# A change to a kernel

A Trainium2 kernel in Tile. Each change is traced through the code before it is run; then its result is given, and at the end why.

## The inputs

The reference program's inputs, by name, type and shape:

~~~text
L0_attn_x: float32 [2, 1024, 512]
L0_attn_ln_gamma: float32 [512]
L0_attn_ln_beta: float32 [512]
L0_attn_W_in: float32 [512, 8]
L0_attn_b_in: float32 [8]
L0_attn_decay_logit: float32 [8]
L0_attn_W_out: float32 [8, 512]
L0_attn_b_out: float32 [512]
L0_attn_D_skip: float32 [512]
L0_attn_W_down: float32 [512, 8]
L0_attn_b_down: float32 [8]
L0_attn_W_up: float32 [8, 512]
L0_attn_b_up: float32 [512]
L0_ffn_W1: float32 [2048, 512]
L0_ffn_W2: float32 [512, 2048]
L0_ffn_W3: float32 [2048, 512]
L1_attn_W_qkv: float32 [1536, 512]
L1_attn_b_qkv: float32 [1536]
L1_attn_W_out: float32 [512, 512]
L1_attn_b_out: float32 [512]
L1_ffn_w_gate: float32 [512, 2048]
L1_ffn_w_up: float32 [512, 2048]
L1_ffn_w_down: float32 [2048, 512]
~~~

## The kernel

This version passes the check below.

~~~python
import math
from contextlib import ExitStack
import concourse.bass as bass
import concourse.tile as tile
from concourse import mybir
from concourse.masks import make_identity
from concourse._compat import with_exitstack
F32 = mybir.dt.float32
BF16 = mybir.dt.bfloat16
AF = mybir.ActivationFunctionType
ALU = mybir.AluOpType
PSUM = bass.MemoryType.PSUM
P = 128
B, S, D = 2, 1024, 512
N = B * S
TT = 512
NTT = N // TT
NJ = TT // P
KC = D // P
HID = 2048
G = 4
GW = HID // G
NC = HID // P
R = 8
NH, HD = 16, 32
HG = NH * HD // P
QT = S // P
EPS = 1e-5
MASKED = -1e30
@with_exitstack
def two_layers(ctx: ExitStack, tc: tile.TileContext, t: dict, out: bass.AP):
    nc = tc.nc
    cst = ctx.enter_context(tc.tile_pool(name="cst", bufs=1))
    res = ctx.enter_context(tc.tile_pool(name="res", bufs=1))
    wp = ctx.enter_context(tc.tile_pool(name="wp", bufs=1))
    sm = ctx.enter_context(tc.tile_pool(name="sm", bufs=3))
    ps = ctx.enter_context(tc.tile_pool(name="ps", bufs=2, space=PSUM))
    def ps_wide(name):
        return ps.tile([P, 2, 512], F32, tag="wide", name=name, bufs=3)
    def ps_out(name):
        return ps.tile([P, 512], F32, tag="out", name=name, bufs=2)
    def ps_tr(name):
        return ps.tile([P, 4, P], F32, tag="wide", name=name, bufs=3)
    x1 = [res.tile([P, NJ, D], F32, tag=f"x1_{i}", name=f"x1_{i}") for i in range(NTT)]
    def load_x(i):
        nc.sync.dma_start(
            out=x1[i], in_=t["x"][i * TT : (i + 1) * TT, :].rearrange("(j p) d -> p j d", p=P)
        )
    def load_cols(w, g, tag, pool=wp):
        sb = pool.tile([P, KC, GW], F32, tag=tag, name=f"{tag}_{w}_{g}", bufs=1)
        nc.sync.dma_start(
            out=sb,
            in_=t[w][:, g * GW : (g + 1) * GW].rearrange("(k p) h -> p k h", p=P),
        )
        return sb
    load_x(0)
    w1 = {0: load_cols("W1T", 0, "wA")}
    w3 = {0: load_cols("W3T", 0, "wB")}
    load_x(1)
    ident = cst.tile([P, P], F32, name="ident")
    make_identity(nc, ident)
    mhalf = cst.tile([P, 4], F32, name="mhalf")
    nc.gpsimd.memset(mhalf, -0.5)
    bqk = cst.tile([P, 2 * HG], F32, name="bqk")
    nc.scalar.dma_start(out=bqk, in_=t["bqk"])
    def rstd_of(mv, n, name):
        ve = sm.tile([P, 4], F32, tag="ve", name=f"ve_{name}")
        nc.vector.tensor_scalar_add(ve[:, :n], mv[:, :n, 1], EPS)
        rs = sm.tile([P, 4], F32, tag="rs", name=f"rs_{name}")
        nc.gpsimd.tensor_tensor(rs[:, :n], ve[:, :n], mhalf[:, :n], ALU.pow)
        return rs
    def normalize(dst, src, n, name):
        st = sm.tile([P, 4, 6], F32, tag="st", name=f"st_{name}")
        mv = sm.tile([P, 4, 2], F32, tag="mv", name=f"mv_{name}")
        for j in range(n):
            nc.vector.bn_stats(st[:, j, :], src[:, j, :])
            nc.vector.bn_aggr(mv[:, j, :], st[:, j, :])
        rs = rstd_of(mv, n, name)
        for j in range(n):
            nc.vector.tensor_scalar(
                dst[:, j, :], src[:, j, :], mv[:, j, 0:1], rs[:, j : j + 1],
                ALU.subtract, ALU.mult,
            )
    def transpose_rows(dst, src, n, j0, name):
        for j in range(n):
            pt = ps_tr(f"pt_{name}_{j}")
            for k in range(KC):
                nc.tensor.transpose(pt[:, k, :], src[:, j, k * P : (k + 1) * P], ident)
            d = dst[:, :, (j0 + j) * P : (j0 + j + 1) * P]
            if j % 2:
                nc.scalar.copy(d, pt)
            else:
                nc.vector.tensor_copy(d, pt)
    def gate_up(h, wa, wb, xt, c, name):
        gu = ps_wide(f"gu_{name}_{c}")
        for half, w in ((0, wa), (1, wb)):
            for k in range(KC):
                nc.tensor.matmul(
                    gu[:, half, :], w[:, k, c * P : (c + 1) * P], xt[:, k, :],
                    start=(k == 0), stop=(k == KC - 1),
                )
        nc.scalar.activation(h[:, c, :], gu[:, 0, :], AF.Silu)
        nc.vector.tensor_mul(h[:, c, :], h[:, c, :], gu[:, 1, :])
    def down(h, wd, i, name, store=False):
        for j in range(NJ):
            po = ps_out(f"po_{name}_{j}")
            for c in range(4):
                nc.tensor.matmul(
                    po, h[:, c, j * P : (j + 1) * P], wd[c],
                    start=(c == 0), stop=(c == 3),
                )
            nc.vector.tensor_add(x1[i][:, j, :], x1[i][:, j, :], po)
            if store:
                r = i * TT + j * P
                nc.sync.dma_start(out=out[r : r + P, :], in_=x1[i][:, j, :])
    xt = {}
    with tc.tile_pool(name="a", bufs=1) as a:
        def bcast(name, pool=a):
            sb = pool.tile([P, D], F32, name=f"{name}_bc")
            nc.scalar.dma_start(out=sb, in_=t[name].partition_broadcast(P))
            return sb
        def per_row(name):
            sb = a.tile([R, 1], F32, name=f"{name}_sb")
            nc.scalar.dma_start(out=sb, in_=t[name])
            return sb
        def thin(name):
            sb = a.tile([P, KC, R], F32, name=f"{name}_sb")
            nc.scalar.dma_start(out=sb, in_=t[name])
            return sb
        def with_bias(w, b):
            sb = a.tile([R + 1, D], F32, name=f"{w}_aug")
            nc.scalar.dma_start(out=sb[:R, :], in_=t[w])
            nc.scalar.dma_start(out=sb[R : R + 1, :], in_=t[b])
            return sb
        gamma, beta, dskip = bcast("gamma"), bcast("beta"), bcast("dskip")
        w_in, w_down = thin("W_in"), thin("W_down")
        b_in, b_down, dlogit = per_row("b_in"), per_row("b_down"), per_row("decay")
        wo_aug, wup_aug = with_bias("W_out", "b_out"), with_bias("W_up", "b_up")
        decay = a.tile([R, 1], F32, name="decay_sig")
        nc.scalar.activation(decay, dlogit, AF.Sigmoid)
        had = ident
        step = 1
        while step < P:
            nxt = a.tile([P, P], F32, tag="had", name=f"had{step}", bufs=2)
            v0 = had.rearrange("p (n two h) -> p n two h", two=2, h=step)
            v1 = nxt.rearrange("p (n two h) -> p n two h", two=2, h=step)
            nc.vector.tensor_add(v1[:, :, 0, :], v0[:, :, 0, :], v0[:, :, 1, :])
            nc.vector.tensor_sub(v1[:, :, 1, :], v0[:, :, 0, :], v0[:, :, 1, :])
            had = nxt
            step *= 2
        w2h = res.tile([P, NC, D], F32, tag="big", name="w2h")
        def fwht_w2(q):
            cols = slice(q * P, (q + 1) * P)
            raw = a.tile([P, NC, P], F32, tag="hid", name=f"w2raw_{q}", bufs=2)
            nc.scalar.dma_start(
                out=raw, in_=t["W2T"][:, cols].rearrange("(c p) d -> p c d", p=P)
            )
            bufs = [
                a.tile([P, NC, P], F32, tag=tag, name=f"w2{tag}_{q}") for tag in ("xp", "y")
            ]
            for k in range(2):
                pw = ps_wide(f"pw_{q}_{k}")
                for m in range(2):
                    c = 8 * k + 4 * m
                    nc.tensor.matmul(
                        pw[:, m, :], had, raw[:, c : c + 4, :], start=True, stop=True
                    )
                nc.scalar.activation(
                    bufs[0][:, 8 * k : 8 * k + 8, :].rearrange("p c d -> p (c d)"),
                    pw.rearrange("p m d -> p (m d)"), AF.Copy, scale=1.0 / math.sqrt(HID),
                )
            src = bufs[0]
            for n, step in enumerate((1, 2, 4, 8)):
                dst = w2h[:, :, cols] if n == 3 else bufs[(n + 1) % 2]
                v0 = src.rearrange("p (n two h) d -> p n two h d", two=2, h=step)
                v1 = dst.rearrange("p (n two h) d -> p n two h d", two=2, h=step)
                nc.vector.tensor_add(v1[:, :, 0], v0[:, :, 0], v0[:, :, 1])
                nc.vector.tensor_sub(v1[:, :, 1], v0[:, :, 0], v0[:, :, 1])
                src = dst
        xn = {}
        def ln_in(i):
            xn[i] = a.tile([P, NJ, D], F32, tag="xn", name=f"xn_{i}", bufs=2)
            normalize(xn[i], x1[i], NJ, f"a{i}")
            xt[i] = res.tile([P, KC, TT], F32, tag=f"xt_{i}", name=f"xt0_{i}")
            transpose_rows(xt[i], xn[i], NJ, 0, f"a{i}")
        def affine(v):
            nc.gpsimd.tensor_mul(v, v, gamma.unsqueeze(1).to_broadcast([P, NJ, D]))
            nc.gpsimd.tensor_add(v, v, beta.unsqueeze(1).to_broadcast([P, NJ, D]))
        def rank8(w, src, name):
            srct = a.tile([P, KC, TT], F32, tag="srct", name=f"srct_{name}")
            transpose_rows(srct, src, NJ, 0, name)
            pu = ps_tr(f"pu_{name}").rearrange("p k c -> p (k c)")
            for k in range(KC):
                nc.tensor.matmul(
                    pu[:R, :], w[:, k, :], srct[:, k, :], start=(k == 0), stop=(k == KC - 1)
                )
            return pu
        def expand(y, ht, w, name):
            for j in range(NJ):
                pe = ps_tr(f"pe_{name}_{j}").rearrange("p k c -> p (k c)")
                nc.tensor.matmul(pe, ht[:, j * P : (j + 1) * P], w, start=True, stop=True)
                nc.vector.tensor_add(y[:, j, :], y[:, j, :], pe)
        scan = {}
        def branch(i):
            xp = a.tile([P, NJ, D], F32, tag="xp", name=f"xp_{i}")
            normalize(xp, xn[i], NJ, f"b{i}")
            affine(xp)
            pu = rank8(w_in, xp, f"u{i}")
            u = a.tile([R, TT], F32, tag="u", name=f"u_{i}")
            nc.scalar.activation(u, pu[:R, :], AF.Identity, bias=b_in)
            ht = a.tile([R + 1, TT], F32, tag="ht", name=f"ht_{i}", bufs=2)
            nc.gpsimd.memset(ht, 1.0)
            first = (i * TT) % S == 0
            nc.vector.tensor_tensor_scan(
                ht[:R, :], decay.to_broadcast([R, TT]), u,
                0.0 if first else scan[i - 1][:R, TT - 1 : TT], ALU.mult, ALU.add,
            )
            scan[i] = ht
            y = a.tile([P, NJ, D], F32, tag="y", name=f"y_{i}")
            nc.gpsimd.tensor_mul(y, xp, dskip.unsqueeze(1).to_broadcast([P, NJ, D]))
            nc.gpsimd.tensor_add(y, y, xn[i])
            expand(y, ht, wo_aug, f"o{i}")
            yp = a.tile([P, NJ, D], F32, tag="xp", name=f"yp_{i}")
            normalize(yp, y, NJ, f"c{i}")
            affine(yp)
            pf = rank8(w_down, yp, f"f{i}")
            hf = a.tile([R + 1, TT], F32, tag="hf", name=f"hf_{i}")
            nc.gpsimd.memset(hf, 1.0)
            nc.scalar.activation(hf[:R, :], pf[:R, :], AF.Relu, bias=b_down)
            expand(y, hf, wup_aug, f"p{i}")
            nc.gpsimd.tensor_add(x1[i], x1[i], y)
        def hidden(g, i):
            h = a.tile([P, 4, TT], F32, tag="hid", name=f"h0_{g}_{i}", bufs=2)
            for c in range(4):
                gate_up(h, w1[g], w3[g], xt[i], c, f"a{g}_{i}")
            return h
        ln_in(0)
        ln_in(1)
        for q in range(4):
            fwht_w2(q)
        load_x(2)
        load_x(3)
        waiting = None
        for g in range(G):
            if g + 1 < G:
                pool = wp if g % 2 else a
                w1[g + 1] = load_cols("W1T", g + 1, "wA", pool)
                w3[g + 1] = load_cols("W3T", g + 1, "wB", pool)
            for i in range(NTT):
                h = hidden(g, i)
                if waiting is not None:
                    wh, wg, wi = waiting
                    down(wh, [w2h[:, 4 * wg + c, :] for c in range(4)], wi, f"a{wg}_{wi}")
                waiting = (h, g, i)
                if g == 0:
                    branch(i)
                    if i + 2 < NTT:
                        ln_in(i + 2)
        wh, wg, wi = waiting
        down(wh, [w2h[:, 4 * wg + c, :] for c in range(4)], wi, f"a{wg}_{wi}")
    wg1 = {0: load_cols("gate", 0, "wA")}
    wu1 = {0: load_cols("up", 0, "wB")}
    with tc.tile_pool(name="b", bufs=1, reuse_waits="tile") as b:
        wqk = {}
        def load_qk(hg):
            wqk[hg] = b.tile([P, KC, 2, P], F32, tag="wqk", name=f"wqk_{hg}", bufs=2)
            for m in range(2):
                nc.sync.dma_start(
                    out=wqk[hg][:, :, m, :],
                    in_=t["WqkvT"][:, m * D + hg * P : m * D + (hg + 1) * P].rearrange(
                        "(k p) c -> p k c", p=P
                    ),
                )
        load_qk(0)
        load_qk(1)
        wv = b.tile([P, KC, D], F32, tag="wvo", name="wv")
        nc.sync.dma_start(
            out=wv, in_=t["WqkvT"][:, 2 * D :].rearrange("(k p) c -> p k c", p=P)
        )
        bv = b.tile([P, HG], F32, name="bv_col")
        nc.scalar.dma_start(out=bv, in_=t["bv"])
        bo = b.tile([P, D], F32, name="bo_bc")
        nc.scalar.dma_start(out=bo, in_=t["bo"].partition_broadcast(P))
        wout = None
        mask = b.tile([P, P], F32, name="mask")
        nc.gpsimd.memset(mask, 0.0)
        nc.gpsimd.affine_select(
            out=mask, in_=mask, compare_op=ALU.is_ge, fill=MASKED,
            base=0, pattern=[[-1, P]], channel_multiplier=1,
        )
        identb = b.tile([P, P], BF16, name="identb")
        nc.vector.tensor_copy(identb, ident)
        onesb = b.tile([P, P], BF16, name="onesb")
        nc.gpsimd.memset(onesb, 1.0)
        ones = b.tile([P, HD], F32, name="ones")
        nc.gpsimd.memset(ones, 1.0)
        parts3 = [b.tile([P, QT, 4, HD], BF16, name=f"parts_{i}") for i in range(2)]
        for z in parts3:
            nc.gpsimd.memset(z, 0.0)
        for i in range(NTT):
            xt[i] = res.tile([P, KC, TT], F32, tag=f"xt_{i}", name=f"xt1_{i}")
            for m in range(2):
                z = b.tile([P, 2, D], F32, tag="pt", name=f"z_{i}_{m}", bufs=4)
                normalize(z, x1[i][:, 2 * m : 2 * m + 2, :], 2, f"d{i}_{m}")
                transpose_rows(xt[i], z, 2, 2 * m, f"d{i}_{m}")
            nc.gpsimd.tensor_add(x1[i], x1[i], bo.unsqueeze(1).to_broadcast([P, NJ, D]))
        att = res.tile([P, HG, N], F32, tag="big", name="att")
        units = [(bb, hg) for bb in range(B) for hg in range(HG)]
        qk, vals = {}, {}
        def project(u, m):
            bb, hg = units[u]
            sb = b.tile([P, S], F32, tag=f"qk{m}", name=f"qk{m}_{u}", bufs=3)
            pq = ps_wide(f"pq_{u}_{m}")
            for n in range(2):
                for k in range(KC):
                    nc.tensor.matmul(
                        pq[:, n, :], wqk[hg][:, k, m, :], xt[2 * bb + n][:, k, :],
                        start=(k == 0), stop=(k == KC - 1),
                    )
            nc.scalar.activation(
                sb, pq.rearrange("p n c -> p (n c)"), AF.Identity,
                bias=bqk[:, m * HG + hg : m * HG + hg + 1],
            )
            qk[u, m] = sb
        def values(bb, n, half):
            if half == 0:
                vals[bb, n] = b.tile([P, NJ, D], F32, tag="v", name=f"v_{bb}_{n}", bufs=3)
            pv = ps_wide(f"pv_{bb}_{n}_{half}")
            for j in range(2):
                c = (2 * half + j) * P
                for k in range(KC):
                    nc.tensor.matmul(
                        pv[:, j, :], xt[2 * bb + n][:, k, c : c + P], wv[:, k, :],
                        start=(k == 0), stop=(k == KC - 1),
                    )
            nc.scalar.copy(vals[bb, n][:, 2 * half : 2 * half + 2, :], pv)
        tops, negs = {}, {}
        def maxima(u, qt, c):
            q, k = qk[u, 0], qk[u, 1]
            if qt == 0:
                tops[u] = sm.tile([P, 2, QT, 4], F32, tag="tops", name=f"tops_{u}", bufs=2)
            e = min((qt + 1) * P - c * 512, 512)
            pair = [ps_wide(f"m_{u}_{qt}_{c}_{p}") for p in range(2)]
            for h in range(4):
                rows = slice(h * HD, (h + 1) * HD)
                nc.tensor.matmul(
                    pair[h // 2][:, h % 2, :e], q[rows, qt * P : (qt + 1) * P],
                    k[rows, c * 512 : c * 512 + e], start=True, stop=True,
                )
            for p in range(2):
                if c == qt // 4:
                    d = pair[p][:, :, e - P : e]
                    nc.vector.tensor_add(d, d, mask.unsqueeze(1).to_broadcast([P, 2, P]))
                nc.vector.tensor_reduce(
                    out=tops[u][:, c, qt, 2 * p : 2 * p + 2], in_=pair[p][:, :, :e],
                    axis=mybir.AxisListType.X, op=ALU.max,
                )
        def shifts(u):
            top = tops.pop(u)
            nc.vector.tensor_tensor(
                top[:, 0, QT // 2 :], top[:, 0, QT // 2 :], top[:, 1, QT // 2 :], ALU.max
            )
            z = parts3[u % 2]
            rest = sm.tile([P, 2, QT, 4], F32, tag="rest", name=f"rest_{u}", bufs=2)
            nc.vector.tensor_scalar_mul(z[:, :, :, 0], top[:, 0], -1.0)
            nc.vector.scalar_tensor_tensor(
                rest[:, 0], top[:, 0], -1.0, z[:, :, :, 0], ALU.mult, ALU.subtract
            )
            nc.vector.tensor_copy(z[:, :, :, 1], rest[:, 0])
            nc.vector.tensor_sub(rest[:, 1], rest[:, 0], z[:, :, :, 1])
            nc.vector.tensor_copy(z[:, :, :, 2], rest[:, 1])
            px = ps.tile([P, QT, P], BF16, tag="wide", name=f"px_{u}", bufs=3)
            for qt in range(QT):
                nc.tensor.transpose(
                    px[:, qt, :], z[:, qt].rearrange("p h e -> p (h e)"), identb
                )
            negs[u] = b.tile([P, S], BF16, tag="neg", name=f"neg_{u}", bufs=2)
            nc.vector.tensor_copy(negs[u], px.rearrange("p t c -> p (t c)"))
        def weights(u, j, kt):
            q, k, neg = qk[u, 0], qk[u, 1], negs[u]
            name = f"{u}_{j}_{kt}"
            s = max(0, kt - 4 * j) * P
            cols = slice(j * 512 + s, (j + 1) * 512)
            pair = [ps_wide(f"s_{name}_{p}") for p in range(2)]
            for h in range(4):
                rows = slice(h * HD, (h + 1) * HD)
                nc.tensor.matmul(
                    pair[h // 2][:, h % 2, s:], k[rows, kt * P : (kt + 1) * P], q[rows, cols],
                    start=True, stop=False,
                )
            for h in range(4):
                rows = slice(h * HD, h * HD + 3)
                nc.tensor.matmul(
                    pair[h // 2][:, h % 2, s:], onesb[rows, :], neg[rows, cols],
                    start=False, stop=True,
                )
            got = []
            for p in range(2):
                pt = b.tile([P, 2, 512], F32, tag="pt", name=f"pt_{name}_{p}", bufs=4)
                nc.scalar.activation(
                    pt[:, :, s:], pair[p][:, :, s:], AF.Exp, scale=1.0 / math.sqrt(HD)
                )
                if kt >= 4 * j:
                    d = pt[:, :, s : s + P]
                    nc.gpsimd.affine_select(
                        out=d, in_=d, compare_op=ALU.is_ge, fill=0.0,
                        base=0, pattern=[[0, 2], [1, P]], channel_multiplier=-1,
                    )
                got.append(pt)
            return u, j, kt, s, got
        held = {}
        def gather(u, j, kt, s, pts):
            bb, hg = units[u]
            if kt == 0:
                held[u, j] = ps_out(f"o_{u}_{j}"), ps_out(f"w_{u}_{j}")
            po, pw = held[u, j]
            last = kt == 4 * j + 3
            v = vals[bb, kt // NJ][:, kt % NJ, hg * P : (hg + 1) * P]
            for dst, w in ((po, None), (pw, ones)):
                for h in range(4):
                    rows = slice(h * HD, (h + 1) * HD)
                    nc.tensor.matmul(
                        dst[rows, s:], v[:, rows] if w is None else w,
                        pts[h // 2][:, h % 2, s:], start=(kt == 0), stop=last,
                        tile_position=(0, h * HD),
                    )
            if last:
                inv = b.tile([P, 512], F32, tag="inv", name=f"inv_{u}_{j}")
                nc.vector.reciprocal(inv, pw)
                o = att[:, hg, bb * S + j * 512 : bb * S + (j + 1) * 512]
                nc.vector.tensor_mul(o, po, inv)
                nc.gpsimd.tensor_scalar_add(o, o, bv[:, hg : hg + 1])
        def load_out():
            nonlocal wout
            wout = b.tile([P, KC, D], F32, tag="wvo", name="wout")
            nc.sync.dma_start(out=wout, in_=t["WoutT"].rearrange("(k p) d -> p k d", p=P))
        def project_out(m):
            po = ps_wide(f"po_{m}")[:, 0, :]
            for k in range(KC):
                nc.tensor.matmul(
                    po, att[:, k, m * P : (m + 1) * P], wout[:, k, :],
                    start=(k == 0), stop=(k == KC - 1),
                )
            r = x1[m // NJ][:, m % NJ, :]
            nc.vector.tensor_add(r, r, po)
        first = [
            (u, qt, c) for u in range(len(units)) for qt in range(QT) for c in range(qt // 4 + 1)
        ]
        second = [
            (u, j, kt) for u in range(len(units)) for j in range(2) for kt in range(4 * j + 4)
        ]
        per, ahead = len(second) // len(units), 14
        between = {}
        for u in range(2, len(units)):
            between.setdefault(per * (u - 2) + 2, []).append((project, u, 0))
            between.setdefault(per * (u - 2) + 6, []).append((project, u, 1))
        for x in range(4):
            between.setdefault(per * 2 + 8 + 3 * x, []).append((values, 1, x // 2, x % 2))
        between.setdefault(per * 2 + 20, []).append((load_out,))
        for m in range(QT):
            between.setdefault(per * 4 + 6 + 4 * m, []).append((project_out, m))
        def do_first(n):
            u, qt, c = first[n]
            maxima(u, qt, c)
            if n + 1 == len(first) or first[n + 1][0] != u:
                shifts(u)
        for m in range(2):
            project(0, m)
        for x in range(4):
            values(0, x // 2, x % 2)
        for n in range(per):
            do_first(n)
            if n in (4, 8):
                project(1, n // 4 - 1)
        for n in range(per, ahead):
            do_first(n)
        behind = None
        for n, (u, j, kt) in enumerate(second):
            now = weights(u, j, kt)
            if behind is not None:
                gather(*behind)
            behind = now
            if n + ahead < len(first):
                do_first(n + ahead)
            for f, *args in between.pop(n, ()):
                if f is project and args[1] == 0:
                    load_qk(units[args[0]][1])
                f(*args)
        gather(*behind)
        for m in range(QT, N // P):
            project_out(m)
    with tc.tile_pool(name="c", bufs=2, reuse_waits="tile") as c_:
        wd_all = res.tile([P, G, 4, D], F32, tag="big", name="wd_all")
        wd = [wd_all[:, g] for g in range(G)]
        def load_down(g):
            nc.scalar.dma_start(
                out=wd[g],
                in_=t["down"][g * GW : (g + 1) * GW, :].rearrange("(p r) d -> p r d", r=4),
            )
        load_down(0)
        def sparse_hidden(g, i):
            name = f"c{g}_{i}"
            h = c_.tile([P, 4, TT], F32, tag="h", name=f"h_{name}")
            for r in range(4):
                gate_up(h, wg1[g], wu1[g], xt[i], r, name)
            ab = c_.tile([P, 4, TT], F32, tag="ab", name=f"ab_{name}")
            nc.scalar.activation(ab, h, AF.Abs)
            pair = ab.rearrange("p (q two) n -> p q two n", two=2)
            hi = c_.tile([P, 2, TT], F32, tag="hi", name=f"hi_{name}")
            lo = c_.tile([P, 2, TT], F32, tag="lo", name=f"lo_{name}")
            first = c_.tile([P, 4, TT], BF16, tag="first", name=f"first_{name}")
            win = first.rearrange("p (q two) n -> p q two n", two=2)
            nc.vector.tensor_tensor(hi, pair[:, :, 0], pair[:, :, 1], ALU.max)
            nc.vector.tensor_tensor(lo, pair[:, :, 0], pair[:, :, 1], ALU.min)
            nc.vector.tensor_tensor(win[:, :, 0], pair[:, :, 0], pair[:, :, 1], ALU.is_ge)
            nc.vector.tensor_tensor(win[:, :, 1], pair[:, :, 0], pair[:, :, 1], ALU.is_lt)
            both = c_.tile([P, 2, TT], BF16, tag="both", name=f"both_{name}")
            nc.vector.tensor_tensor(both[:, 0], lo[:, 0], hi[:, 1], ALU.is_ge)
            nc.vector.tensor_tensor(both[:, 1], lo[:, 1], hi[:, 0], ALU.is_gt)
            way = c_.tile([P, TT], BF16, tag="way", name=f"way_{name}")
            nc.vector.tensor_sub(way, both[:, 0], both[:, 1])
            wide = way.unsqueeze(1).to_broadcast([P, 2, TT])
            nc.vector.tensor_add(first[:, 0:2], first[:, 0:2], wide)
            nc.vector.tensor_sub(first[:, 2:4], first[:, 2:4], wide)
            nc.vector.scalar_tensor_tensor(h, first, 1.0, h, ALU.is_ge, ALU.mult)
            return h
        waiting = None
        for g in range(G):
            if g + 1 < G:
                load_down(g + 1)
            if g + 1 < G:
                pool = wp if g % 2 else c_
                wg1[g + 1] = load_cols("gate", g + 1, "wA", pool)
                wu1[g + 1] = load_cols("up", g + 1, "wB", pool)
            for i in range(NTT):
                h = sparse_hidden(g, i)
                if waiting is not None:
                    wh, wg, wi = waiting
                    down(wh, [wd[wg][:, r, :] for r in range(4)], wi, f"c{wg}_{wi}", wg == G - 1)
                waiting = (h, g, i)
        wh, wg, wi = waiting
        down(wh, [wd[wg][:, r, :] for r in range(4)], wi, f"c{wg}_{wi}", True)
def kernel(**inputs):
    import numpy as np
    import concourse.bacc as bacc
    from concourse.bass_utils import run_bass_kernel_spmd
    v = {name: np.asarray(a) for name, a in inputs.items()}
    def thin(w):
        return w.reshape(KC, P, R).transpose(1, 0, 2)
    def by_member(w):
        return w.reshape(D, G, P, 4).transpose(0, 1, 3, 2).reshape(D, HID)
    b_qkv = v["L1_attn_b_qkv"]
    given = {
        "x": v["L0_attn_x"].reshape(N, D),
        "gamma": v["L0_attn_ln_gamma"],
        "beta": v["L0_attn_ln_beta"],
        "dskip": v["L0_attn_D_skip"],
        "W_in": thin(v["L0_attn_W_in"]),
        "b_in": v["L0_attn_b_in"].reshape(R, 1),
        "decay": v["L0_attn_decay_logit"].reshape(R, 1),
        "W_out": v["L0_attn_W_out"],
        "b_out": v["L0_attn_b_out"].reshape(1, D),
        "W_down": thin(v["L0_attn_W_down"]),
        "b_down": v["L0_attn_b_down"].reshape(R, 1),
        "W_up": v["L0_attn_W_up"],
        "b_up": v["L0_attn_b_up"].reshape(1, D),
        "W1T": v["L0_ffn_W1"].T,
        "W3T": v["L0_ffn_W3"].T,
        "W2T": v["L0_ffn_W2"].T,
        "WqkvT": v["L1_attn_W_qkv"].T,
        "bqk": b_qkv[: 2 * D].reshape(2 * HG, P).T,
        "bv": b_qkv[2 * D :].reshape(HG, P).T,
        "WoutT": v["L1_attn_W_out"].T,
        "bo": v["L1_attn_b_out"],
        "gate": by_member(v["L1_ffn_w_gate"]),
        "up": by_member(v["L1_ffn_w_up"]),
        "down": v["L1_ffn_w_down"],
    }
    nc = bacc.Bacc("TRN2", target_bir_lowering=False, num_devices=1)
    arrays, aps = {}, {}
    for name, a in given.items():
        a = np.ascontiguousarray(a)
        arrays[f"in_{name}"] = a
        aps[name] = nc.dram_tensor(
            f"in_{name}", a.shape, mybir.dt.from_np(a.dtype), kind="ExternalInput"
        ).ap()
    out = nc.dram_tensor("out_x", (N, D), F32, kind="ExternalOutput").ap()
    with tile.TileContext(nc) as tc:
        two_layers(tc, aps, out)
    r = run_bass_kernel_spmd(nc, [arrays], core_ids=[0])
    return r.results[0]["out_x"].reshape(B, S, D)
~~~

## The check

Each version is built for the chip and then run in the instruction-level simulator with its race detector on. The run must end, and the outputs must be finite and agree with the reference within bounds. A version can fail by a data race, a semaphore race, a deadlock, NaN or inf, wrong values, a read of memory that it has not written, or a refusal by the build. The simulator fills memory that was never written with NaN and refuses most reads of bytes that still belong to an earlier tile. Tile gives a tile its slot at its first write; tiles of one tag take their slots in the order in which the code first writes them, while other ready work may be reordered; a deadlock over slots is found when the kernel is built.

## Change 1, to the kernel above

~~~diff
--- before.py
+++ after.py
@@ -32,13 +32,12 @@
     nc = tc.nc
     cst = ctx.enter_context(tc.tile_pool(name="cst", bufs=1))
     res = ctx.enter_context(tc.tile_pool(name="res", bufs=1))
-    wp = ctx.enter_context(tc.tile_pool(name="wp", bufs=1))
     sm = ctx.enter_context(tc.tile_pool(name="sm", bufs=3))
     ps = ctx.enter_context(tc.tile_pool(name="ps", bufs=2, space=PSUM))
     def ps_wide(name):
         return ps.tile([P, 2, 512], F32, tag="wide", name=name, bufs=3)
-    def ps_out(name):
-        return ps.tile([P, 512], F32, tag="out", name=name, bufs=2)
+    def ps_bank(name, which):
+        return ps.tile([P, 512], F32, tag=f"bank{which}", name=name, bufs=1)
     def ps_tr(name):
         return ps.tile([P, 4, P], F32, tag="wide", name=name, bufs=3)
     x1 = [res.tile([P, NJ, D], F32, tag=f"x1_{i}", name=f"x1_{i}") for i in range(NTT)]
@@ -46,17 +45,14 @@
         nc.sync.dma_start(
             out=x1[i], in_=t["x"][i * TT : (i + 1) * TT, :].rearrange("(j p) d -> p j d", p=P)
         )
-    def load_cols(w, g, tag, pool=wp):
-        sb = pool.tile([P, KC, GW], F32, tag=tag, name=f"{tag}_{w}_{g}", bufs=1)
+    def load_cols(pool, w, g, tag):
+        sb = pool.tile([P, KC, GW], F32, tag=tag, name=f"{tag}_{w}_{g}", bufs=2)
         nc.sync.dma_start(
             out=sb,
             in_=t[w][:, g * GW : (g + 1) * GW].rearrange("(k p) h -> p k h", p=P),
         )
         return sb
     load_x(0)
-    w1 = {0: load_cols("W1T", 0, "wA")}
-    w3 = {0: load_cols("W3T", 0, "wB")}
-    load_x(1)
     ident = cst.tile([P, P], F32, name="ident")
     make_identity(nc, ident)
     mhalf = cst.tile([P, 4], F32, name="mhalf")
@@ -103,7 +99,7 @@
         nc.vector.tensor_mul(h[:, c, :], h[:, c, :], gu[:, 1, :])
     def down(h, wd, i, name, store=False):
         for j in range(NJ):
-            po = ps_out(f"po_{name}_{j}")
+            po = ps_bank(f"po_{name}_{j}", j % 2)
             for c in range(4):
                 nc.tensor.matmul(
                     po, h[:, c, j * P : (j + 1) * P], wd[c],
@@ -115,6 +111,9 @@
                 nc.sync.dma_start(out=out[r : r + P, :], in_=x1[i][:, j, :])
     xt = {}
     with tc.tile_pool(name="a", bufs=1) as a:
+        w1 = {0: load_cols(a, "W1T", 0, "wA")}
+        w3 = {0: load_cols(a, "W3T", 0, "wB")}
+        load_x(1)
         def bcast(name, pool=a):
             sb = pool.tile([P, D], F32, name=f"{name}_bc")
             nc.scalar.dma_start(out=sb, in_=t[name].partition_broadcast(P))
@@ -148,7 +147,7 @@
             nc.vector.tensor_sub(v1[:, :, 1, :], v0[:, :, 0, :], v0[:, :, 1, :])
             had = nxt
             step *= 2
-        w2h = res.tile([P, NC, D], F32, tag="big", name="w2h")
+        w2h = a.tile([P, NC, D], F32, name="w2h")
         def fwht_w2(q):
             cols = slice(q * P, (q + 1) * P)
             raw = a.tile([P, NC, P], F32, tag="hid", name=f"w2raw_{q}", bufs=2)
@@ -243,9 +242,8 @@
         waiting = None
         for g in range(G):
             if g + 1 < G:
-                pool = wp if g % 2 else a
-                w1[g + 1] = load_cols("W1T", g + 1, "wA", pool)
-                w3[g + 1] = load_cols("W3T", g + 1, "wB", pool)
+                w1[g + 1] = load_cols(a, "W1T", g + 1, "wA")
+                w3[g + 1] = load_cols(a, "W3T", g + 1, "wB")
             for i in range(NTT):
                 h = hidden(g, i)
                 if waiting is not None:
@@ -258,8 +256,6 @@
                         ln_in(i + 2)
         wh, wg, wi = waiting
         down(wh, [w2h[:, 4 * wg + c, :] for c in range(4)], wi, f"a{wg}_{wi}")
-    wg1 = {0: load_cols("gate", 0, "wA")}
-    wu1 = {0: load_cols("up", 0, "wB")}
     with tc.tile_pool(name="b", bufs=1, reuse_waits="tile") as b:
         wqk = {}
         def load_qk(hg):
@@ -277,8 +273,8 @@
         nc.sync.dma_start(
             out=wv, in_=t["WqkvT"][:, 2 * D :].rearrange("(k p) c -> p k c", p=P)
         )
-        bv = b.tile([P, HG], F32, name="bv_col")
-        nc.scalar.dma_start(out=bv, in_=t["bv"])
+        bv = b.tile([P, D], F32, name="bv_bc")
+        nc.scalar.dma_start(out=bv, in_=t["bv"].partition_broadcast(P))
         bo = b.tile([P, D], F32, name="bo_bc")
         nc.scalar.dma_start(out=bo, in_=t["bo"].partition_broadcast(P))
         wout = None
@@ -300,40 +296,37 @@
         for i in range(NTT):
             xt[i] = res.tile([P, KC, TT], F32, tag=f"xt_{i}", name=f"xt1_{i}")
             for m in range(2):
-                z = b.tile([P, 2, D], F32, tag="pt", name=f"z_{i}_{m}", bufs=4)
+                z = b.tile([P, 2, D], F32, tag="pt", name=f"z_{i}_{m}", bufs=5)
                 normalize(z, x1[i][:, 2 * m : 2 * m + 2, :], 2, f"d{i}_{m}")
                 transpose_rows(xt[i], z, 2, 2 * m, f"d{i}_{m}")
             nc.gpsimd.tensor_add(x1[i], x1[i], bo.unsqueeze(1).to_broadcast([P, NJ, D]))
-        att = res.tile([P, HG, N], F32, tag="big", name="att")
+        att = {}
         units = [(bb, hg) for bb in range(B) for hg in range(HG)]
         qk, vals = {}, {}
-        def project(u, m):
+        def project(u, m, n):
             bb, hg = units[u]
-            sb = b.tile([P, S], F32, tag=f"qk{m}", name=f"qk{m}_{u}", bufs=3)
-            pq = ps_wide(f"pq_{u}_{m}")
-            for n in range(2):
-                for k in range(KC):
-                    nc.tensor.matmul(
-                        pq[:, n, :], wqk[hg][:, k, m, :], xt[2 * bb + n][:, k, :],
-                        start=(k == 0), stop=(k == KC - 1),
-                    )
+            if n == 0:
+                qk[u, m] = b.tile([P, S], F32, tag=f"qk{m}", name=f"qk{m}_{u}", bufs=3)
+            pq = ps_bank(f"pq_{u}_{m}_{n}", 1)
+            for k in range(KC):
+                nc.tensor.matmul(
+                    pq, wqk[hg][:, k, m, :], xt[2 * bb + n][:, k, :],
+                    start=(k == 0), stop=(k == KC - 1),
+                )
             nc.scalar.activation(
-                sb, pq.rearrange("p n c -> p (n c)"), AF.Identity,
+                qk[u, m][:, n * TT : (n + 1) * TT], pq, AF.Identity,
                 bias=bqk[:, m * HG + hg : m * HG + hg + 1],
             )
-            qk[u, m] = sb
-        def values(bb, n, half):
-            if half == 0:
+        def values(bb, n, j):
+            if j == 0:
                 vals[bb, n] = b.tile([P, NJ, D], F32, tag="v", name=f"v_{bb}_{n}", bufs=3)
-            pv = ps_wide(f"pv_{bb}_{n}_{half}")
-            for j in range(2):
-                c = (2 * half + j) * P
-                for k in range(KC):
-                    nc.tensor.matmul(
-                        pv[:, j, :], xt[2 * bb + n][:, k, c : c + P], wv[:, k, :],
-                        start=(k == 0), stop=(k == KC - 1),
-                    )
-            nc.scalar.copy(vals[bb, n][:, 2 * half : 2 * half + 2, :], pv)
+            pv = ps_bank(f"pv_{bb}_{n}_{j}", 1)
+            for k in range(KC):
+                nc.tensor.matmul(
+                    pv, xt[2 * bb + n][:, k, j * P : (j + 1) * P], wv[:, k, :],
+                    start=(k == 0), stop=(k == KC - 1),
+                )
+            nc.vector.tensor_add(vals[bb, n][:, j, :], pv, bv)
         tops, negs = {}, {}
         def maxima(u, qt, c):
             q, k = qk[u, 0], qk[u, 1]
@@ -396,7 +389,10 @@
                 )
             got = []
             for p in range(2):
-                pt = b.tile([P, 2, 512], F32, tag="pt", name=f"pt_{name}_{p}", bufs=4)
+                if kt == 0:
+                    pt = b.tile([P, 2, 512], F32, tag=f"acc{p}", name=f"acc_{name}_{p}", bufs=2)
+                else:
+                    pt = b.tile([P, 2, 512], F32, tag="pt", name=f"pt_{name}_{p}", bufs=5)
                 nc.scalar.activation(
                     pt[:, :, s:], pair[p][:, :, s:], AF.Exp, scale=1.0 / math.sqrt(HD)
                 )
@@ -408,38 +404,58 @@
                     )
                 got.append(pt)
             return u, j, kt, s, got
-        held = {}
+        held, sums = {}, {}
         def gather(u, j, kt, s, pts):
             bb, hg = units[u]
             if kt == 0:
-                held[u, j] = ps_out(f"o_{u}_{j}"), ps_out(f"w_{u}_{j}")
-            po, pw = held[u, j]
+                held[u, j] = ps_bank(f"o_{u}_{j}", 0)
+                sums[u, j] = pts
+            po = held[u, j]
             last = kt == 4 * j + 3
             v = vals[bb, kt // NJ][:, kt % NJ, hg * P : (hg + 1) * P]
-            for dst, w in ((po, None), (pw, ones)):
-                for h in range(4):
-                    rows = slice(h * HD, (h + 1) * HD)
-                    nc.tensor.matmul(
-                        dst[rows, s:], v[:, rows] if w is None else w,
-                        pts[h // 2][:, h % 2, s:], start=(kt == 0), stop=last,
-                        tile_position=(0, h * HD),
+            for h in range(4):
+                rows = slice(h * HD, (h + 1) * HD)
+                nc.tensor.matmul(
+                    po[rows, s:], v[:, rows], pts[h // 2][:, h % 2, s:],
+                    start=(kt == 0), stop=last, tile_position=(0, h * HD),
+                )
+            if kt:
+                for acc, pt in zip(sums[u, j], pts):
+                    nc.gpsimd.tensor_add(acc[:, :, s:], acc[:, :, s:], pt[:, :, s:])
+            if last:
+                if hg == 0:
+                    att[bb, j] = b.tile(
+                        [P, HG, 512], F32, tag="att", name=f"att_{bb}_{j}", bufs=3
                     )
-            if last:
-                inv = b.tile([P, 512], F32, tag="inv", name=f"inv_{u}_{j}")
-                nc.vector.reciprocal(inv, pw)
-                o = att[:, hg, bb * S + j * 512 : bb * S + (j + 1) * 512]
-                nc.vector.tensor_mul(o, po, inv)
-                nc.gpsimd.tensor_scalar_add(o, o, bv[:, hg : hg + 1])
+                nc.scalar.copy(att[bb, j][:, hg, :], po)
+        inv = {}
+        def total(u, j):
+            pw = ps_bank(f"w_{u}_{j}", 1)
+            for h in range(4):
+                rows = slice(h * HD, (h + 1) * HD)
+                nc.tensor.matmul(
+                    pw[rows, :], ones, sums[u, j][h // 2][:, h % 2, :],
+                    start=True, stop=True, tile_position=(0, h * HD),
+                )
+            inv[u, j] = b.tile([P, 512], F32, tag="inv", name=f"inv_{u}_{j}", bufs=1)
+            nc.scalar.copy(inv[u, j], pw)
+        def divide(u, j, q):
+            bb, hg = units[u]
+            r = inv[u, j][:, q * P : (q + 1) * P]
+            nc.vector.reciprocal(r, r)
+            if q == 3:
+                o = att[bb, j][:, hg, :]
+                nc.gpsimd.tensor_mul(o, o, inv[u, j])
         def load_out():
             nonlocal wout
             wout = b.tile([P, KC, D], F32, tag="wvo", name="wout")
             nc.sync.dma_start(out=wout, in_=t["WoutT"].rearrange("(k p) d -> p k d", p=P))
         def project_out(m):
-            po = ps_wide(f"po_{m}")[:, 0, :]
+            po = ps_bank(f"po_{m}", 1)
             for k in range(KC):
                 nc.tensor.matmul(
-                    po, att[:, k, m * P : (m + 1) * P], wout[:, k, :],
-                    start=(k == 0), stop=(k == KC - 1),
+                    po, att[m // QT, m // NJ % 2][:, k, m % NJ * P : (m % NJ + 1) * P],
+                    wout[:, k, :], start=(k == 0), stop=(k == KC - 1),
                 )
             r = x1[m // NJ][:, m % NJ, :]
             nc.vector.tensor_add(r, r, po)
@@ -451,27 +467,35 @@
         ]
         per, ahead = len(second) // len(units), 14
         between = {}
+        def put(n, *what):
+            between.setdefault(n, []).append(what)
+        for n, (u, j, kt) in enumerate(second):
+            if kt == 4 * j + 3:
+                put(n + 3, total, u, j)
+                for q in range(4):
+                    put(n + 4 + q // 2, divide, u, j, q)
         for u in range(2, len(units)):
-            between.setdefault(per * (u - 2) + 2, []).append((project, u, 0))
-            between.setdefault(per * (u - 2) + 6, []).append((project, u, 1))
-        for x in range(4):
-            between.setdefault(per * 2 + 8 + 3 * x, []).append((values, 1, x // 2, x % 2))
-        between.setdefault(per * 2 + 20, []).append((load_out,))
+            put(per * (u - 2), load_qk, units[u][1])
+            for x in range(4):
+                put(per * (u - 2) + 2 + 2 * x, project, u, x // 2, x % 2)
+        for x in range(8):
+            put(per * 2 + 3 + 2 * x, values, 1, x // 4, x % 4)
+        put(per * 2 + 20, load_out)
         for m in range(QT):
-            between.setdefault(per * 4 + 6 + 4 * m, []).append((project_out, m))
+            put(per * 4 + 9 + 2 * m, project_out, m)
         def do_first(n):
             u, qt, c = first[n]
             maxima(u, qt, c)
             if n + 1 == len(first) or first[n + 1][0] != u:
                 shifts(u)
-        for m in range(2):
-            project(0, m)
         for x in range(4):
-            values(0, x // 2, x % 2)
+            project(0, x // 2, x % 2)
+        for x in range(8):
+            values(0, x // 4, x % 4)
         for n in range(per):
             do_first(n)
-            if n in (4, 8):
-                project(1, n // 4 - 1)
+            if n % 3 == 2:
+                project(1, n // 6, n // 3 % 2)
         for n in range(per, ahead):
             do_first(n)
         behind = None
@@ -483,16 +507,19 @@
             if n + ahead < len(first):
                 do_first(n + ahead)
             for f, *args in between.pop(n, ()):
-                if f is project and args[1] == 0:
-                    load_qk(units[args[0]][1])
                 f(*args)
         gather(*behind)
+        for n in sorted(between):
+            for f, *args in between[n]:
+                f(*args)
         for m in range(QT, N // P):
             project_out(m)
     with tc.tile_pool(name="c", bufs=2, reuse_waits="tile") as c_:
-        wd_all = res.tile([P, G, 4, D], F32, tag="big", name="wd_all")
-        wd = [wd_all[:, g] for g in range(G)]
+        wg1 = {0: load_cols(c_, "gate", 0, "wA")}
+        wu1 = {0: load_cols(c_, "up", 0, "wB")}
+        wd = {}
         def load_down(g):
+            wd[g] = c_.tile([P, 4, D], F32, tag="wd", name=f"wd_{g}")
             nc.scalar.dma_start(
                 out=wd[g],
                 in_=t["down"][g * GW : (g + 1) * GW, :].rearrange("(p r) d -> p r d", r=4),
@@ -529,9 +556,8 @@
             if g + 1 < G:
                 load_down(g + 1)
             if g + 1 < G:
-                pool = wp if g % 2 else c_
-                wg1[g + 1] = load_cols("gate", g + 1, "wA", pool)
-                wu1[g + 1] = load_cols("up", g + 1, "wB", pool)
+                wg1[g + 1] = load_cols(c_, "gate", g + 1, "wA")
+                wu1[g + 1] = load_cols(c_, "up", g + 1, "wB")
             for i in range(NTT):
                 h = sparse_hidden(g, i)
                 if waiting is not None:
@@ -569,7 +595,7 @@
         "W2T": v["L0_ffn_W2"].T,
         "WqkvT": v["L1_attn_W_qkv"].T,
         "bqk": b_qkv[: 2 * D].reshape(2 * HG, P).T,
-        "bv": b_qkv[2 * D :].reshape(HG, P).T,
+        "bv": b_qkv[2 * D :],
         "WoutT": v["L1_attn_W_out"].T,
         "bo": v["L1_attn_b_out"],
         "gate": by_member(v["L1_ffn_w_gate"]),
~~~

### Trace

1. The diff in order.
 - `wp` goes. `ps_out` (tag `out`, 2 slots) becomes `ps_bank` with tags `bank0` and `bank1`, one slot each. `load_cols` takes a pool and uses 2 slots. The first `w1`, `w3` and `load_x(1)` move into pool `a`.
 - `down` alternates bank0 and bank1. `w2h` moves from `res` to `a`.
 - `bv` is [P, 512], broadcast, and the host array becomes flat. Tag `pt` goes from 4 to 5 slots.
 - `project` and `values` work one bank at a time through bank1. `values` adds `bv` on VectorE.
 - `weights` puts kt = 0 into tags `acc0`/`acc1`, 2 slots each. `gather` writes only `po` in bank0, sums exponentials on GpSimd and copies to `att`, a tag with 3 slots.
 - New `total` (bank1, `inv` with 1 slot) and `divide`. `project_out` uses bank1. The `between` schedule is rewritten and drained at the end.
 - Pool `c` holds its own weights and `wd`, 2 slots each.

2. SBUF space in phase a. Fixed part: x1 32768, xt 32768, cst about 560, sm about 1600, giving 67696.
 - Pool a: wA and wB 32768, three broadcasts 6144, thin 256, small rows 128, augmented 4096, had 1024, w2h 32768, hid 16384, xp 8192, y 8192, xn 16384, srct 8192, u/ht/hf 8192. Sum 142720; total 210416.
 - The older layout had 16384 in `wp`, 16384 in `a` and 32768 in `res` for the same items, so the total is unchanged. About 208 KiB is usable, so it fits.

3. SBUF space in phase b: wqk 8192, wvo 8192, bv and bo 4096, mask, identb, onesb and ones 1152, parts 4096, pt 20480, qk 24576, v 24576, neg 4096, acc 16384, att 24576, inv 2048. Sum 142464; with 67696 it is 210160, which fits. Phase c is 112640 plus the fixed part. PSUM: wide 3×2 banks plus two single banks is 8.

4. Operand legality. Does GpSimd touch PSUM? `nc.gpsimd.tensor_add(acc..., pt...)` and `nc.gpsimd.tensor_mul(o, o, inv)` are all SBUF. `nc.vector.tensor_add(vals..., pv, bv)` has one PSUM input, within the limit that the Trainium skill's PSUM page gives. `total` writes four 32-partition quadrants of one bank, each with `start=True`; the zero region is bank × written quadrants (same page), so none clears another's bits. Closed.

5. Does `acc` hold written bytes over its whole width? For kt = 0, s = max(0, -4j)·P = 0, so Exp writes all 512 columns of both halves. Later adds cover `s:` only, and masked columns contribute nothing. Closed.

6. Schedule numbers. per = 96/8 = 12. Unit u, j = 0 has n = 12u..12u+3; j = 1 has n = 12u+4..12u+11. `gather` for index n runs in trip n+1. `total` is put at last+3.
 - First: (0,0) ends at 3, total at 6, divides at 7 and 8. (0,1) ends at 11, total at 14.
 - Last: (7,1) ends at 95, total at 98, divides at 99 and 100; the drain loop runs these before `project_out(8)`. Closed for order.

7. `att` has 3 slots for four tiles. `att_1_1` is first written by the copy in gather(4,1,7), trip 60. The last readers of `att_0_0` are project_out(0..3) at 57, 59, 61, 63. Does the copy block the later readers? None needs att_1_1, so as ready work they may overtake the copy and free att_0_0. No cycle shows here.

8. `v` has 3 slots and four tiles: v_0_0, v_0_1, v_1_0, v_1_1. `put(per * 2 + 3 + 2 * x, values, 1, x // 4, x % 4)` gives x = 0 at 27 (v_1_0, third slot) and x = 4 at 35 (v_1_1). Which release can supply v_1_1?
 - v_0_0 is read by `vals[bb, kt // NJ]` for bb = 0 and kt 0..3, through unit 3, j = 1: n = 40..43, gathered in trips 41..44.
 - v_0_1 is read until n = 47. v_1_0 belongs to batch 1, first read from unit 4.
 - So v_1_1 waits for gather(3,1,0..3), which lies later in the code. That alone is no cycle if those gathers can overtake.

9. What does the waiting values(1,1,0) hold? Its matmuls write `pv_1_1_0` in bank1, which need no `v` slot. The only reader is `nc.vector.tensor_add(vals[bb, n][:, j, :], pv, bv)`, the first write of v_1_1. Until that add runs, bank1's one slot is not released. Every later bank1 tile stands behind it, since tiles of one tag are first written in code order.

10. Do the gathers of (3,1) need a later bank1 tile? The q and k of unit 3 come from `project` at 14, 16, 18, 20, before 35. Their exponentials at kt = 0 need acc slots:
 - `acc_2_1_0_*` is taken at n = 28. Its last reader is total(2,1): last index 35, put at 38, a bank1 tile `w_2_1` behind pv_1_1_0.
 - `acc_3_0_0_*` is taken at n = 36, in the slot freed by total(2,0) at 30. Its last reader is total(3,0): last 39, put at 42, also behind.
 - `acc_3_1_0_*` is the third at n = 40, with `bufs=2`. Both slots are held.

11. Following the chain: v_1_1 waits for v_0_0's release; that needs gather(3,1,0), which reads acc_3_1_0; that needs acc_2_1_0 released; that needs total(2,1); that needs bank1; that needs the add into v_1_1. Could total(2,1) overtake? Trip 38 against trip 35 on a one-slot tag forbids it. Could the other acc slot come free? Only through total(3,0), behind the same bank. Nothing in the chain depends on engine timing.

12. Did the earlier version form the same ring? There a waiting values tile held one of three `wide` slots, and the row sums had their own `out` bank with no acc tiles, so the ring is new.

13. The rest, briefly. In pool c, wA, wB and wd rotate two slots, with g+1 loaded while the delayed `down` still reads g-1. That `down` follows the new group's first hidden and needs no newer weight, so it frees. `down` with bank0 and bank1 releases each after its add.

14. Weighing: space, operand legality and initial writes close, and `att` closes by overtaking. The ring of step 11 holds on any schedule that keeps tag order and should surface at slot allocation during the build, before any values are computed. The forecast is a deadlock.

Verdict before the run: it deadlocks (chance of passing: 4 in 100).

### Result

The version deadlocked.

~~~text
DeadlockException: Deadlock detected!
Tile wout_4232 (needed by I-4233, InstDMACopy from kernel.py::452) is waiting for a slot of tag 'wvo' of pool 'b' (bufs=1); all of that tag's slots are held by wv_2071.
Tile wqk_3_4836 (needed by I-4837, InstDMACopy from kernel.py::264) is waiting for a slot of tag 'wqk' of pool 'b' (bufs=2); all of that tag's slots are held by wqk_1_3922, wqk_2_4382.
Tile v_1_1_3882 (needed by I-3888, InstTensorTensor from kernel.py::329) is waiting for a slot of tag 'v' of pool 'b' (bufs=3); all of that tag's slots are held by v_0_0_2326, v_0_1_2351, v_1_0_3562.
Tile pv_1_1_1_3956 (needed by I-3957, InstMatmult from kernel.py::325) is waiting for a slot of tag 'bank1' of pool 'ps' (bufs=1); all of that tag's slots are held by pv_1_1_0_3883.
Tile acc_3_1_0_0_4056 (needed by I-4057, InstActivation from kernel.py::396) is waiting for a slot of tag 'acc0' of pool 'b' (bufs=2); all of that tag's slots are held by acc_2_1_0_0_3579, acc_3_0_0_0_3899.
Tile acc_3_1_0_1_4058 (needed by I-4059, InstActivation from kernel.py::396) is waiting for a slot of tag 'acc1' of pool 'b' (bufs=2); all of that tag's slots are held by acc_2_1_0_1_3581, acc_3_0_0_1_3902.
Tile m_4_6_1_0_4181 (needed by I-4183, InstMatmult from kernel.py::339) is waiting for a slot of tag 'wide' of pool 'ps' (bufs=3); all of that tag's slots are held by s_3_1_0_0_4046, s_3_1_0_1_4047, s_3_1_3_1_4162.
Tile pt_3_1_3_1_4173 (needed by I-4174, InstActivation from kernel.py::396) is waiting for a slot of tag 'pt' of pool 'b' (bufs=5); all of that tag's slots are held by pt_3_1_1_0_4094, pt_3_1_1_1_4096, pt_3_1_2_0_4129, pt_3_1_2_1_4131, pt_3_1_3_0_4171.
If the tiles on a line above must be live at the same time, raise bufs= for their tag or give some of them another tag.
  line 614, in kernel: with tile.TileContext(nc) as tc:
~~~

## Trying a fix

Step 11 found this ring. The message confirms it: v_1_1 faces v_0_0, v_0_1 and v_1_0, pv_1_1_0 holds bank1, and acc_3_1_0_0 and acc_3_1_0_1 face the unit 2 and 3 sums. The same early-write slip shows in step 7: att_1_1 at trip 60, project_out(3) at 63.

~~~diff
--- before.py
+++ after.py
@@ -480,8 +480,8 @@
                 put(per * (u - 2) + 2 + 2 * x, project, u, x // 2, x % 2)
         for x in range(8):
-            put(per * 2 + 3 + 2 * x, values, 1, x // 4, x % 4)
-        put(per * 2 + 20, load_out)
+            put(per * 2 + 3 + 2 * x + 10 * (x // 4), values, 1, x // 4, x % 4)
+        put(per * 2 + 28, load_out)
         for m in range(QT):
-            put(per * 4 + 9 + 2 * m, project_out, m)
+            put(per * 4 + 5 + 2 * m, project_out, m)
         def do_first(n):
             u, qt, c = first[n]
~~~

v_1_1 is now written at trips 45 to 51, after v_0_0's last gather at 44 and before its own first read at 57. wout loads at 52, behind wv's last use; project_out(0) to project_out(3) run at 53 to 59, before att_1_1 at 60. Space and slot counts stay. In pool c, wd still relies on overtaking, and values or races have not been tested yet, so some risk remains. Chance of passing: 88 in 100.

The patched version passed the check.

The pass confirms that the moved calls remove the ring for the check; the patched version was not run on a chip. It cures the fault. It gives up earlier value work, since `values(1, 1, 0)` moves from trip 35 to 45, and the earlier `load_out`, moved from 44 to 52. The `project_out` hunk was not tested alone, so it is not shown to be needed. What the try calls "the same early-write slip" is only alike in call order: `project_out(2)`, `total(4, 1)`, `project(7, 0, 0)` and `project_out(3)` need nothing from att_1_1, so the ring of step 11 has no counterpart there.

## Why change 1 failed

The rule that decides the case comes from the check's rules: tiles of one tag are first written in code order, so a later tile cannot pass one that keeps a one-slot tag. Before the change, `values` took its banks from the three-slot tag `wide`, the row sums had their own bank in tag `out`, and there were no `acc` tiles to hold.

On a chip. The build stops while the instructions are being ordered, so no program exists and nothing reaches a chip.

The trace in hindsight. The forecast was right, and steps 8 to 11 decided it.

Step 12 is false in "a waiting values tile held one of three `wide` slots". The passing kernel calls `values(1, 1, 0)` at 24 + 8 + 6 = 38 and `values(1, 1, 1)` at 41, both before trip 44, so two wait and hold two of three. The third slot, and row sums in tag `out` with no `acc` tiles, protected it.

The space sums of steps 2 and 3 recount correctly, and the build reported a deadlock instead. The `att` rotation of step 7 is not settled by either run: the first build stopped on the ring, and the patched version also moves `project_out`, so that its calls 0 to 3 stand before the first write of att_1_1.

To carry over. When work moves to a tag with fewer slots, in PSUM or SBUF, check every tile there whose reader first writes a tile of a full tag. If the waiting tiles hold all slots of the first tag, and freeing the full tag needs a later tile of the first, even through accumulators, the build deadlocks.
